# A change to a kernel

A Trainium2 kernel in raw Bass. Each change is traced through the code before it is run; then its result is given, and at the end why.

## The inputs

The reference program's inputs, by name, type and shape:

~~~text
x: float32 [32, 64, 1024]
itok_B_0_15: int32 [32]
L0_cond_weights: float32 [16, 64, 64]
L0_ffn_w_gate: float32 [8, 341, 128]
L0_ffn_w_up: float32 [8, 341, 128]
L0_ffn_w_down: float32 [8, 128, 341]
~~~

## The kernel

This version passes the check below. Parts that the changes do not touch are left out, as marked.

~~~python
from contextlib import ExitStack
import concourse.bass as bass
from concourse import mybir
ALU = mybir.AluOpType
ACT = mybir.ActivationFunctionType
F32 = mybir.dt.float32
F16 = mybir.dt.float16
I32 = mybir.dt.int32
AX = mybir.AxisListType
P = 128
TOK = 256
SUB = TOK // P
TRIPLES = [(1, 2, 3), (1, 4, 5), (1, 7, 6), (2, 4, 6), (2, 5, 7), (3, 4, 7), (3, 6, 5)]
GAM = (1, -1, 1, 1)
TAU = (-1, 1, -1, -1)
G2 = (-1, 1)
T2 = (-1, 1)
def octonion_signs():
    s = {(0, 0): 1}
    for i in range(1, 8):
        s[0, i] = 1
        s[i, 0] = 1
        s[i, i] = -1
    for a, b, c in TRIPLES:
        for x, y in ((a, b), (b, c), (c, a)):
            s[x, y] = 1
            s[y, x] = -1
    return [[s[i ^ k, i] for i in range(8)] for k in range(8)]
RHO = (1, 1, 1, 1, 1, 1, 1, -1)
KAPPA = (1, 1, 1, -1, 1, 1, 1, 1)
F_SIGN = {(0, 0): (1, 1, -1, 1), (0, 1): (1, -1, -1, -1), (1, 0): (-1, 1, 1, -1), (1, 1): (1, 1, -1, -1)}
def parity(n):
    return -1 if bin(n).count("1") % 2 else 1
def weight(*terms):
    return tuple(sorted(terms))
def plan():
    e = octonion_signs()
    part, q, pr, r = {}, {}, {}, {}
    for K in range(4):
        for p in range(4):
            a, b, c, d = e[K][p], e[K][p + 4], e[K + 4][p], e[K + 4][p + 4]
            A = K ^ p
            B = A + 4
            if GAM[K] * a * d == TAU[p]:
                part[K, p] = (A, a)
                r[0, K, p] = (weight((B, b), (A, -a * TAU[p])), p + 4)
                r[1, K, p] = (weight((B, c), (A, -a * GAM[K])), p)
            else:
                part[K, p] = (B, b * TAU[p])
                r[0, K, p] = (weight((A, a), (B, -b * TAU[p])), p)
                r[1, K, p] = (weight((A, d), (B, -b * GAM[K])), p + 4)
    for a in range(2):
        for b in range(2):
            X, Y = part[2 * a, 2 * b], part[2 * a, 2 * b + 1]
            Z, W = part[2 * a + 1, 2 * b], part[2 * a + 1, 2 * b + 1]
            if X[0] == W[0] and G2[a] * X[1] * W[1] == T2[b]:
                q[a, b] = weight(X)
                pr[2 * a, b] = (weight(Y, (X[0], -T2[b] * X[1])), 2 * b + 1)
                pr[2 * a + 1, b] = (weight(Z, (X[0], -G2[a] * X[1])), 2 * b)
            else:
                q[a, b] = weight((Y[0], T2[b] * Y[1]))
                pr[2 * a, b] = (weight(X, (Y[0], -T2[b] * Y[1])), 2 * b)
                pr[2 * a + 1, b] = (weight(W, (Y[0], -G2[a] * Y[1])), 2 * b + 1)
    for K in range(4):
        for h in range(2):
            total = {}
            def add(w, f, i):
                for j, s in w:
                    total[j, i] = total.get((j, i), 0) + s * f
            def add_s(w, f, p):
                add(w, f, p)
                add(w, f * TAU[p], p + 4)
            f = GAM[K] if h else 1
            g = G2[K // 2] if K % 2 else 1
            for b in range(2):
                add_s(q[K // 2, b], f * g, 2 * b)
                add_s(q[K // 2, b], f * g * T2[b], 2 * b + 1)
                add_s(pr[K, b][0], f, pr[K, b][1])
            for p in range(4):
                add(*(r[h, K, p][0], 1, r[h, K, p][1]))
            k = K + 4 * h
            assert {x: v for x, v in total.items() if v} == {(i ^ k, i): e[k][i] for i in range(8)}
    return q, pr, r
def down_plan():
    e = octonion_signs()
    corr = {}
    for h in range(2):
        for v in range(2):
            for K in range(4):
                for p in range(4):
                    j = K ^ p
                    given = RHO[K + 4 * h] * KAPPA[p + 4 * v] * F_SIGN[h, v][j] * sum(
                        parity(K & r) * parity(j & r) * parity(p & r) for r in range(4)) // 4
                    if given != e[K + 4 * h][p + 4 * v]:
                        assert (h, v, p) not in corr
                        corr[h, v, p] = (K, weight((j + 4 * (h ^ v), 8 * e[K + 4 * h][p + 4 * v])))
            assert sorted(corr[h, v, p][0] for p in range(4)) == [0, 1, 2, 3]
    return corr
def build(nc, x, cond, cond_w, w_gate, w_up, w_down, out):
    NB, C, D = x.shape
    H8, D8 = w_gate.shape[1], w_gate.shape[2]
    NT = NB * C // TOK
    BPT = TOK // C
    assert D8 == P and D == 8 * P and 2 * C == P and w_down.shape == (8, P, H8)
    WIN = [0, P, H8 - P]
    DUP = 2 * P - WIN[2]
    NQ = len(WIN)
    CHUNKS = [(K, w) for w in range(NQ) for K in range(4)]
    NC = len(CHUNKS)
    NU = NC // 2
    NR = 2 * NQ
    NOP = 14
    HALF = D // 2
    TOP = float(2 ** 12)
    Y_AFTER = {2: 0, 4: 1, 6: 2, 8: 3}
    Y_AFTER_FIRST = {6: 0, 7: 1, 8: 2, 9: 3}
    TURN_AFTER = {1: 0, 3: 1, 5: 2}
    Y_MAX_AFTER, Y_CHAIN_AFTER = 9, 10
    BACK_AFTER = (5, 7)
    LAST_OF_DVE = (1, 3)
    LAST_OF_POOL = tuple(k for k in range(NR) if k not in LAST_OF_DVE)
    G_AFTER = 9
    POOL_SLOTS = (5, 7)
    Y_PIECES = [slice(8, 14), slice(0, 4), slice(4, 8)]
    wq, wpr, wr = plan()
    corr = down_plan()
    slots = {weight((j, 1)): j for j in range(8)}
    for w in [*wq.values(), *(v[0] for v in wpr.values()), *(v[0] for v in wr.values())]:
        slots.setdefault(w, len(slots))
    NSLOT = len(slots)
    xr = x.rearrange("b c t -> (b c) t")
    outr = out.rearrange("b c t -> (b c) t")
    with ExitStack() as ctx:
        def sb(name, shape, dt):
            return ctx.enter_context(nc.sbuf_tensor(name, shape, dt))
        def sem(name):
            return ctx.enter_context(nc.semaphore(name))
        table = [sb("gate_table", [P, NSLOT, NQ, P], F16), sb("up_table", [P, NSLOT, NQ, P], F16)]
        down_u = sb("down_u", [P, NQ, 2, 4, 2, P], F16)
        down_c = sb("down_c", [P, NQ, 2, 4, 2, P], F16)
        y_op = sb("y_op", [P, NOP, 2, TOK], F16)
        y_f = sb("y_f", [P, NOP, TOK], F32)
        h_op = sb("h_op", [P, NC, 2, 2, TOK], F16)
        z_op = sb("z_op", [P, NR, 2, 4, TOK], F16)
        h_f = sb("h_f", [P, NC, 2, TOK], F32)
        h_pairs = sb("h_pairs", [P, 2, 2, TOK], F32)
        z_f = sb("z_f", [P, 4, TOK], F32)
        x_in = sb("x_in", [P, SUB, D], F32)
        o_sb = sb("o_sb", [P, SUB, D], F32)
        cond_bd = sb("cond_bd", [P, SUB, P], F32)
        q_sb = sb("q_sb", [P, 2, TOK], F32)
        p_sb = sb("p_sb", [P, 2, TOK], F32)
        g_sb = sb("g_sb", [P, 2, 2, TOK], F32)
        u_sb = sb("u_sb", [P, 2, TOK], F32)
        ud_sb = sb("ud_sb", [P, 2, 2, P], F32)
        wd_sb = sb("wd_sb", [P, 2, 2, 2, P], F32)
        ident = sb("ident", [P, P], F16)
        ones = sb("ones", [P, P], F32)
        ones_w2 = sb("ones_w2", [P, P], F32)
        idx_sb = sb("idx_sb", [1, NB], I32)
        small = sb("small", [P, 64], F32)
        ps = ctx.enter_context(nc.psum_tensor("ps", [P, 8, 512], F32))
        h_op_f32 = h_op[:].rearrange("p a b c t -> p (a b c t)").bitcast(F32)
        z_op_f32 = z_op[:].rearrange("p a b c t -> p (a b c t)").bitcast(F32)
        h_f_flat = h_f[:].rearrange("p a b t -> p (a b t)")
        raw_n = NQ * 8 * P
        raw = [h_op_f32[:, 0:raw_n].rearrange("p (w j d) -> p w j d", w=NQ, j=8),
               h_op_f32[:, raw_n:2 * raw_n].rearrange("p (w j d) -> p w j d", w=NQ, j=8)]
# ... lines 169 to 176 left out
        def col(n, w=1):
            return small[:, n:n + w]
# ... lines 179 to 183 left out
        gate_scale, up_scale = col(21), col(22)
        h_max1, h_all, h_pow, h_down, h_up, down_scale = col(23), col(24), col(25), col(26), col(27), col(28)
        warm = col(29)
        h_max = col(32, NC)
        Q_BANK, Y_BANK = 6, 7
        def bank_r(s, m):
            return ps[:, 3 * s + m, :].rearrange("p (h t) -> p h t", h=2)
        def bank_pr(s):
            return ps[:, 3 * s + 2, :].rearrange("p (m t) -> p m t", m=2)
        bank_q = ps[:, Q_BANK, :].rearrange("p (m t) -> p m t", m=2)
        def bank_y(T, r):
            n = [Y_BANK, 0, 1, 2][r] if isinstance(T, int) and T == 0 else Y_BANK
            return ps[:, n, :].rearrange("p (i t) -> p i t", i=2)
        total = ps[:, Q_BANK, 0:1]
        def bank_t(n):
            return ps[:, n, :].bitcast(F16).rearrange("p (j d) -> p j d", j=8)
        def down_banks(s):
            return {"c0": ps[:, 3 * s, :].rearrange("p (k o) -> p k o", k=4),
                    "c1": ps[:, 3 * s + 1, :].rearrange("p (k o) -> p k o", k=4),
                    "u0": ps[:, 3 * s + 2, :].rearrange("p (r h o) -> p r h o", r=2, h=2),
                    "u1": ps[:, Q_BANK + s, :].rearrange("p (r h o) -> p r h o", r=2, h=2)}
        gate_loaded = [sem(f"gate_loaded_{w}") for w in range(NQ)]
# ... lines 206 to 228 left out
        down_g_ready_dve = sem("down_g_ready_dve")
        y_done = sem("y_done")
        y_copied = sem("y_copied")
        y_summed = sem("y_summed")
        y_max_ready = sem("y_max_ready")
        y_all_ready = sem("y_all_ready")
        y_chain = sem("y_chain")
        ffn_scales_set = sem("ffn_scales_set")
        y_hi_ready = sem("y_hi_ready")
        y_ready = sem("y_ready")
        q_done = sem("q_done")
        q_copied = sem("q_copied")
        products = sem("products")
        p_ready = sem("p_ready")
        g_ready = sem("g_ready")
        u_ready = sem("u_ready")
        silu_ready = sem("silu_ready")
        h_ready = sem("h_ready")
        h_max_ready = sem("h_max_ready")
        h_max1_ready = sem("h_max1_ready")
        h_all_ready = sem("h_all_ready")
        reduce_due = sem("reduce_due")
        h_chain = sem("h_chain")
        down_scale_ready = sem("down_scale_ready")
        h_hi_ready = sem("h_hi_ready")
        h_lo_ready = sem("h_lo_ready")
        pairs_ready = sem("pairs_ready")
        z_ready = sem("z_ready")
        z_ready_last = sem("z_ready_last")
        pairs_ready_last = sem("pairs_ready_last")
        z_hi_ready = sem("z_hi_ready")
        z_lo_ready = sem("z_lo_ready")
        parts_read = sem("parts_read")
        last_c_done = sem("last_c_done")
        last_u1_done = sem("last_u1_done")
        down_done = sem("down_done")
        ud_ready = sem("ud_ready")
        wd_ready = sem("wd_ready")
        c_added = sem("c_added")
        w_added = sem("w_added")
        o_ready = sem("o_ready")
        def rows_of(T):
            if isinstance(T, int) and T == NT - 1:
                return h_f_flat[:, 0:SUB * D].rearrange("p (s t) -> p s t", s=SUB)
            return o_sb[:]
        def round_buffer(T, k):
            if isinstance(T, int) and T == NT - 1 and k > 0:
                return x_in[:, k - 1].rearrange("p (r t) -> p r t", r=4) if k < 3 else y_f[:, 4 * k - 12:4 * k - 8]
            return z_f[:]
        def pair_up(eng, add, pairs, k):
            w, v = divmod(k, 2)
            for r0 in range(2):
                signs = [KAPPA[2 * a + 1 + 4 * v] * parity(r0) for a in range(2)]
                a_runs = [(slice(0, 2), signs[0])] if signs[0] == signs[1] else [
                    (slice(a, a + 1), signs[a]) for a in range(2)]
                for a, sign in a_runs:
                    c = 4 * w + 2 * a.start
                    n = a.stop - a.start
                    op = add(pairs[:, a, r0, :], h_f[:, c:c + 2 * n - 1:2, v, :],
                             h_f[:, c + 1:c + 2 * n:2, v, :], sign)
            return op
        def finish_round(add, dst, pairs):
            add(dst[:, 0:2], pairs[:, 0], pairs[:, 1], 1)
            return add(dst[:, 2:4], pairs[:, 0], pairs[:, 1], -1)
        def later(T):
            return not isinstance(T, int) or T > 0
        easy = [w for w, n in slots.items() if n >= 8 and len(w) == 2 and w[0][1] > 0]
        by_pool = [easy[-n:] for n in POOL_SLOTS]
        DVE_SLOTS = [NSLOT - 8 - n for n in POOL_SLOTS]
        g_blocks = []
        for (h, v), f in F_SIGN.items():
            for r in range(4):
                r1, r0 = divmod(r, 2)
                terms = [(4 * (h ^ v) + 2 * a + (r0 ^ (f[2 * a] != f[2 * a + 1])), f[2 * a] * (1, parity(r1))[a])
                         for a in range(2)]
                g_blocks.append((down_u[:, :, v, r, h, :], tuple(terms)))
        g_of_dve = [b for b in g_blocks if b[1][0][1] < 0 and b[1][1][1] < 0]
        g_of_pool = [b for b in g_blocks if b not in g_of_dve]
        def back_to_outputs(eng, T, s, r0, halves=range(2)):
            n = SUB * T + s
            if r0 == 0:
                eng.wait_ge(c_added, n + SUB + 1)
                eng.wait_ge(wd_ready, n + SUB + 1)
            o = rows_of(T)[:, s, :].rearrange("p (h a b o) -> p h a b o", h=2, a=2, b=2)
            for h in halves:
                for k0 in range(2):
                    signs = [RHO[4 * h + 2 * k1 + k0] * parity(k0 & r0) for k1 in range(2)]
                    k1_runs = [(slice(0, 2), signs[0])] if signs[0] == signs[1] else [
                        (slice(k1, k1 + 1), signs[k1]) for k1 in range(2)]
                    for k1, sign in k1_runs:
                        dst = o[:, h, k1, k0, :]
                        last = eng.tensor_tensor(dst, dst, wd_sb[:, k1, r0, h, :],
                                                 ALU.add if sign > 0 else ALU.subtract)
            return last
        block = ctx.enter_context(nc.Block())
        @block.sync
        def _(sp):
            def load_x(T):
                if later(T):
                    sp.wait_ge(y_done, 4 * T)
                sp.dma_start(x_in[:], xr[bass.ds(T * TOK, TOK), :].rearrange("(s p) t -> p s t", p=P)
                             ).then_inc(x_loaded, 16)
            def load_cond(T):
                for b in range(BPT):
                    h = b % 2
                    which = sp.value_load(idx_sb[0:1, bass.ds(T * BPT + b, 1)], min_val=0,
                                          max_val=cond_w.shape[0] - 1)
                    sp.dma_start(cond_bd[C * h:C * h + C, b // 2, C * h:C * h + C],
                                 cond_w[bass.ds(which, 1), :, :].rearrange("a c d -> (a c) d")
                                 ).then_inc(cond_loaded, 16)
            def load_residual(T):
                if isinstance(T, int) and T == NT - 1:
                    sp.wait_ge(h_lo_ready, NC * T + 4)
                    sp.wait_ge(z_lo_ready, NR * T + 3)
                elif later(T):
                    sp.wait_ge(out_stored, 16 * SUB * T)
                sp.dma_start(rows_of(T), xr[bass.ds(T * TOK, TOK), :].rearrange("(s p) t -> p s t", p=P)
                             ).then_inc(residual_loaded, 16)
            def store(T, s):
                sp.wait_ge(o_ready, SUB * T + s + 2)
                sp.dma_start(outr[bass.ds(T * TOK + s * P, P), :], rows_of(T)[:, s, :]).then_inc(out_stored, 16)
            sp.dma_start(idx_sb[:], cond.rearrange("(a b) -> a b", a=1)).then_inc(idx_loaded, 16)
            for w in range(NQ):
                sp.dma_start(raw[0][:, w], w_gate[:, WIN[w]:WIN[w] + P, :].rearrange("j o d -> o j d")
                             ).then_inc(gate_loaded[w], 16)
            load_x(0)
            sp.wait_ge(idx_loaded, 16)
            sp.wait_ge(cond_zeroed, 1)
            load_cond(0)
            for w in range(NQ):
                sp.dma_start(raw[1][:, w], w_up[:, WIN[w]:WIN[w] + P, :].rearrange("j o d -> o j d")
                             ).then_inc(up_loaded[w], 16)
            sp.dma_start(raw_down, w_down.rearrange("j o d -> o j d")).then_inc(down_loaded, 16)
            load_x(1)
            load_cond(1)
            sp.wait_ge(transposed, 3 * NQ)
            load_residual(0)
# ... lines 366 to 380 left out
            for h in range(2):
                sp.wait_ge(o_ready, SUB * NT + h + 1)
                sp.dma_start(outr[bass.ds((NT - 1) * TOK + P, P), h * HALF:(h + 1) * HALF],
                             rows_of(NT - 1)[:, 1, h * HALF:(h + 1) * HALF]).then_inc(out_stored, 16)
            sp.wait_ge(out_stored, 16 * (SUB * NT + 1))
        @block.gpsimd
        def _(pool):
# ... lines 388 to 395 left out
            def signed_add(dst, a, b, sign):
                return pool.tensor_tensor(dst, a, b, ALU.add if sign > 0 else ALU.subtract)
            def all_max(T, own_ready, own, everyone, done):
                pool.wait_ge(own_ready, T + 1)
                pool.sem_inc(reduce_due, 1)
                pool.partition_all_reduce(everyone, own, P, bass.bass_isa.ReduceOp.max).then_inc(done, 1)
            def all_max_h(T):
                all_max(T, h_max1_ready, h_max1, h_all, h_all_ready)
            def all_max_y(T):
                all_max(T, y_max_ready, y_max, y_all, y_all_ready)
            def sum_y(T):
                pool.wait_ge(y_copied, 4 * T + 4)
                if later(T):
                    pool.wait_ge(y_ready, 3 * T)
                for lo, hi in ((0, 1), (1, 2), (2, 4)):
                    signed_add(y_f[:, 8 + lo:8 + hi], y_f[:, lo:hi], y_f[:, 4 + lo:4 + hi], TAU[lo]
                               ).then_inc(y_summed, 1)
                pool.wait_ge(y_summed, 5 * T + 3)
                for b in range(2):
                    signed_add(y_f[:, 12 + b], y_f[:, 8 + 2 * b], y_f[:, 9 + 2 * b], T2[b]
                               ).then_inc(y_summed, 1)
            assert TAU[2] == TAU[3]
            def pairs(T, k):
                pool.wait_ge(h_ready, NC * T + 4 * (k // 2) + 4)
                pool.wait_ge(z_ready, NR * T + k + 1)
                pair_up(pool, signed_add, h_pairs, k).then_inc(pairs_ready, 1)
            def finish(T, k):
                pool.wait_ge(pairs_ready, NR * T + k + 1)
                pool.wait_ge(z_lo_ready, NR * T + k + 1)
                finish_round(signed_add, round_buffer(T, k), h_pairs).then_inc(z_ready, 1)
            def round_of_last_tile(k):
                T, i = NT - 1, LAST_OF_POOL.index(k)
                if k == 0:
                    pool.wait_ge(y_done, 4 * NT)
                    pool.wait_ge(y_ready, 3 * NT)
                    pool.wait_ge(z_lo_ready, NR * T + 1)
                pool.wait_ge(z_ready, NR * T + i + 1)
                pair_up(pool, signed_add, h_pairs, k).then_inc(pairs_ready, 1)
                pool.wait_ge(pairs_ready, NR * T + i + 1)
                finish_round(signed_add, round_buffer(T, k), h_pairs).then_inc(z_ready, 1)
            def back(T, s):
                back_to_outputs(pool, T, s, 0).then_inc(w_added, 1)
                pool.wait_ge(w_added, SUB * T + s + 1)
                back_to_outputs(pool, T, s, 1).then_inc(o_ready, 1)
            def first_rounds(T):
                pairs(T, 0)
                finish(T, 0)
                pairs(T, 1)
            def other_rounds(T):
                for k in range(1, NR):
                    finish(T, k)
                    if k + 1 < NR:
                        pairs(T, k + 1)
            def add_terms(dst, get, w):
                (ja, sa), (jb, sb_) = w
                return signed_add(dst, get(ja), get(jb), sb_) if sa > 0 else signed_add(dst, get(jb), get(ja), -1)
            def build_slots(m):
                t = table[m]
                pool.wait_ge(turned, NQ * (m + 1))
                for w in by_pool[m]:
                    add_terms(t[:, slots[w]], lambda j: t[:, j], w).then_inc(slots_by_pool, 1)
            def down_weights():
                pool.wait_ge(turned, 3 * NQ)
                pool.memset(down_t[0:DUP, NQ - 1], 0.0).then_inc(dup_zeroed, 1)
                pool.wait_ge(dup_zeroed, 1)
                for r0 in range(2):
                    signed_add(down_pairs[:, :, r0::2, :], down_t[:, :, 0::2, :], down_t[:, :, 1::2, :],
                               parity(r0)).then_inc(down_paired, 1)
                pool.wait_ge(down_paired, 2)
                for dst, w in g_of_pool:
                    add_terms(dst, lambda j: down_pairs[:, :, j, :], w).then_inc(down_g_ready, 1)
# ... lines 467 to 488 left out
        def _(act):
            def copy_y(T, r):
                act.wait_ge(y_done, 4 * T + r + 1)
                if later(T):
                    act.wait_ge(y_ready, 3 * T)
                act.activation(y_f[:, 2 * r:2 * r + 2, :], bank_y(T, r), ACT.Copy).then_inc(y_copied, 1)
            def y_hi(T, pieces=range(len(Y_PIECES))):
                act.wait_ge(y_chain, 4 * T + 4)
                act.wait_ge(y_summed, 5 * T + 5)
                if later(T):
                    act.wait_ge(products, 3 * NC * T)
                for ops in (Y_PIECES[i] for i in pieces):
                    act.activation(y_op[:, ops, 0, :], y_f[:, ops], ACT.Copy, scale=y_up
                                   ).then_inc(y_hi_ready, 1)
            def h_hi(T, c):
                if c == 0:
                    act.wait_ge(h_chain, 4 * (T + 1))
                    if not (isinstance(T, int) and T == NT - 1):
                        act.wait_ge(down_done, SUB * (T + 1))
                act.activation(h_op[:, c, :, 0, :], h_f[:, c], ACT.Copy, scale=h_up).then_inc(h_hi_ready, 1)
            def z_hi(T, k):
                if not (isinstance(T, int) and T == NT - 1):
                    act.wait_ge(z_ready, NR * T + k + 2)
                elif k in LAST_OF_POOL:
                    act.wait_ge(z_ready, NR * T + LAST_OF_POOL.index(k) + 2)
                else:
                    act.wait_ge(z_ready_last, LAST_OF_DVE.index(k) + 1)
                act.activation(z_op[:, k, 0], round_buffer(T, k), ACT.Copy, scale=h_up).then_inc(z_hi_ready, 1)
            def chunk(T, c):
# ... lines 518 to 527 left out
                if c == 0:
                    act.wait_ge(ffn_scales_set, 2 * (T + 1))
                if c == NC - 1 and not later(T):
                    y_hi(1, range(1))
                act.wait_ge(g_ready, n + 1)
                act.activation(g_sb[:, c % 2], g_sb[:, c % 2], ACT.Silu, scale=gate_scale
                               ).then_inc(silu_ready, 1)
            def copy_down(T, sub_tiles=range(SUB)):
                for s in sub_tiles:
                    if isinstance(T, int) and (T, s) == (NT - 1, SUB - 1):
                        act.wait_ge(last_u1_done, 1)
                    else:
                        act.wait_ge(down_done, SUB * (T + 1) + s + 1)
                    act.wait_ge(down_scale_ready, T + 1)
                    act.wait_ge(wd_ready, SUB * T + s + SUB)
                    act.activation(ud_sb[:], down_banks(s)["u1"], ACT.Copy, scale=down_scale
                                   ).then_inc(ud_ready, 1)
            def turned_out(n, dst, w):
                act.wait_ge(transposed, n + 1)
                act.activation(dst, bank_t(w), ACT.Copy).then_inc(turned, 1)
            def sum_abs(n, src, size, dst):
                if n > 0:
                    act.wait_ge(abs_summed, n)
                act.activation(junk[:, 0:size], src, ACT.Abs, accum_out=dst).then_inc(abs_summed, 1)
# ... lines 552 to 557 left out
            def sum_abs_up(w):
                act.wait_ge(up_loaded[w], 16)
                sum_abs(NQ + w, raw[1][:, w].rearrange("p j d -> p (j d)"), 8 * P, abs_sum[1][:, w:w + 1])
# ... lines 561 to 574 left out
            for c in range(NC):
# ... lines 576 to 582 left out
                if c > max(TURN_AFTER):
                    act.wait_ge(dup_zeroed, 1)
                    n = -(-len(corr) // (NC - max(TURN_AFTER) - 2))
                    i = n * (c - max(TURN_AFTER) - 1)
                    for (h, v, p), (_, w) in list(corr.items())[i:i + n]:
                        (j, eight), = w
                        act.activation(down_c[:, :, v, p, h, :], down_t[:, :, j, :], ACT.Copy, scale=float(eight)
                                       ).then_inc(down_c_ready, 1)
            y_hi(1, range(1, len(Y_PIECES)))
            act.wait_ge(down_c_ready, len(corr))
            act.wait_ge(down_g_ready, len(g_of_pool))
            act.wait_ge(down_g_ready_dve, len(g_of_dve))
            with act.Fori(1, NT - 1) as T:
                for c in range(NC):
# ... lines 597 to 604 left out
            for w in range(NQ):
                if w < NQ - 1:
                    act.wait_ge(parts_read, w + 1)
                else:
                    copy_down(NT - 2, range(1, 2))
                for c in range(4 * w, 4 * w + 4):
# ... lines 611 to 615 left out
        def _(dve):
            counts = (8 * H8 * P,) * 3
            def signed_add(dst, a, b, sign):
                return dve.tensor_tensor(dst, a, b, ALU.add if sign > 0 else ALU.subtract)
            def scales(m):
                dve.wait_ge(total_ready, m + 1)
                for dst, f in ((scale[m], 1.0), (half[m], 0.5), (minus_half[m], -0.5)):
                    dve.tensor_scalar(dst, total, f / counts[m], None, ALU.mult).then_inc(scale_ready, 1)
            def ternary(m, dst, src, part=0):
                dve.wait_ge(scale_ready, 3 * (m + 1))
                dve.tensor_scalar(dst, src, minus_half[m], None, ALU.is_lt).then_inc(compared, 1)
                dve.wait_ge(compared, m + part + 1)
                dve.scalar_tensor_tensor(out=dst, in0=src, scalar=half[m], in1=dst, op0=ALU.is_gt,
                                         op1=ALU.subtract).then_inc(tern_ready, 1)
            def combine(dst, get, w):
                if len(w) == 1:
                    return dve.tensor_scalar(dst, get(w[0][0]), float(w[0][1]), None, ALU.mult)
                (ja, sa), (jb, sb_) = w
                if sa > 0:
                    return signed_add(dst, get(ja), get(jb), sb_)
                if sb_ > 0:
                    return signed_add(dst, get(jb), get(ja), -1)
                return dve.scalar_tensor_tensor(out=dst, in0=get(ja), scalar=-1.0, in1=get(jb), op0=ALU.mult,
                                                op1=ALU.subtract)
            def build_table(m):
                t = table[m]
                dve.wait_ge(turned, NQ * (m + 1))
                for w, s in slots.items():
                    if s >= 8 and w not in by_pool[m]:
                        combine(t[:, s], lambda j: t[:, j], w).then_inc(slots_built, 1)
            def y_scale(T):
                dve.wait_ge(y_copied, 4 * T + 4)
                dve.tensor_reduce(y_max, y_f[:, 0:8, :], AX.XY, ALU.max, apply_absolute_value=True
                                  ).then_inc(y_max_ready, 1)
            def power_of_two(T, all_ready, everyone, pow2, down, up, chain):
                dve.wait_ge(all_ready, T + 1)
                dve.tensor_scalar(everyone, everyone, 2.0 ** -100, None, ALU.max).then_inc(chain, 1)
                dve.wait_ge(chain, 4 * T + 1)
                dve.tensor_scalar(pow2.bitcast(I32), everyone.bitcast(I32), 0x7F800000, None, ALU.bitwise_and
                                  ).then_inc(chain, 1)
                dve.wait_ge(chain, 4 * T + 2)
                dve.tensor_scalar(down, pow2, 1.0 / TOP, None, ALU.mult).then_inc(chain, 1)
                dve.wait_ge(chain, 4 * T + 3)
                dve.reciprocal(up, down).then_inc(chain, 1)
            def y_power(T):
                power_of_two(T, y_all_ready, y_all, y_pow, y_down, y_up, y_chain)
            def h_power(T):
                power_of_two(T, h_all_ready, h_all, h_pow, h_down, h_up, h_chain)
                dve.wait_ge(h_chain, 4 * T + 4)
            def ffn_scales(T):
                dve.wait_ge(y_chain, 4 * T + 4)
                if later(T):
                    dve.wait_ge(h_ready, NC * T)
                dve.tensor_scalar(gate_scale, y_down, scale[0], None, ALU.mult).then_inc(ffn_scales_set, 1)
                dve.tensor_scalar(up_scale, y_down, scale[1], None, ALU.mult).then_inc(ffn_scales_set, 1)
            def y_lo(T, pieces):
                dve.wait_ge(y_chain, 4 * T + 4)
                for i in pieces:
                    ops = Y_PIECES[i]
                    dve.wait_ge(y_hi_ready, 3 * T + i + 1)
                    dve.scalar_tensor_tensor(out=y_op[:, ops, 1, :], in0=y_f[:, ops], scalar=y_up,
                                             in1=y_op[:, ops, 0, :], op0=ALU.mult, op1=ALU.subtract
                                             ).then_inc(y_ready, 1)
            def lo_part(dst, src, hi):
                return dve.scalar_tensor_tensor(out=dst, in0=src, scalar=h_up, in1=hi, op0=ALU.mult,
                                                op1=ALU.subtract)
            def h_lo(T, c):
                dve.wait_ge(h_hi_ready, NC * T + c + 1)
                lo_part(h_op[:, c, :, 1, :], h_f[:, c], h_op[:, c, :, 0, :]).then_inc(h_lo_ready, 1)
            def z_lo(T, k):
                dve.wait_ge(z_hi_ready, NR * T + k + 1)
                lo_part(z_op[:, k, 1], round_buffer(T, k), z_op[:, k, 0]).then_inc(z_lo_ready, 1)
            def split_h(w):
                for c in range(4 * w, 4 * w + 4):
                    h_lo(NT - 1, c)
            def split_z(w):
                for k in range(2 * w, 2 * w + 2):
                    z_lo(NT - 1, k)
            def split_window(w):
                split_h(w)
                split_z(w)
            def round_of_last_tile(k):
                i = LAST_OF_DVE.index(k)
                if i == 0:
                    dve.wait_ge(h_ready, NC * NT)
                    dve.wait_ge(y_done, 4 * NT)
                    dve.wait_ge(y_ready, 3 * NT)
                else:
                    dve.wait_ge(z_ready_last, i)
                pair_up(dve, signed_add, g_sb, k).then_inc(pairs_ready_last, 1)
                dve.wait_ge(pairs_ready_last, i + 1)
                finish_round(signed_add, round_buffer(NT - 1, k), g_sb).then_inc(z_ready_last, 1)
            def add_p(dst, bank, m, K):
                pm = p_sb[:, m:m + 1, :]
                if GAM[K] > 0:
                    return dve.tensor_tensor(dst, bank, pm.broadcast_to([P, 2, TOK]), ALU.add)
                signed_add(dst[:, 0], bank[:, 0], p_sb[:, m], 1)
                return signed_add(dst[:, 1], bank[:, 1], p_sb[:, m], -1)
            def chunk(T, c, with_max):
# ... lines 715 to 718 left out
                if c > 0 or later(T):
                    dve.wait_ge(u_ready, n)
                signed_add(p_sb[:], bank_pr(s), q_sb[:], G2[K // 2] if K % 2 else 1).then_inc(p_ready, 1)
                if later(T):
                    h_lo(T - 1, c)
                dve.wait_ge(p_ready, n + 1)
                dve.wait_ge(products, 3 * n + 2)
                if c >= 2 or later(T):
                    dve.wait_ge(h_ready, n - 1)
                add_p(g_sb[:, s], bank_r(s, 0), 0, K).then_inc(g_ready, 1)
                dve.wait_ge(products, 3 * n + 3)
                if c > 0 or later(T):
                    dve.wait_ge(h_ready, n)
                add_p(u_sb[:], bank_r(s, 1), 1, K).then_inc(u_ready, 1)
                if later(T):
                    if c % 2 == 0:
                        z_lo(T - 1, c // 2)
                    dve.wait_ge(h_lo_ready, n - NC + 1)
                    dve.wait_ge(pairs_ready, NR * (T - 1) + 2 * (c // 4) + 2)
                if c == NC - 1 and not later(T):
                    y_lo(1, range(1))
                dve.wait_ge(silu_ready, n + 1)
                dve.wait_ge(u_ready, n + 1)
                dve.scalar_tensor_tensor(out=h_f[:, c], in0=u_sb[:], scalar=up_scale, in1=g_sb[:, s],
                                         op0=ALU.mult, op1=ALU.mult).then_inc(h_ready, 1)
                if with_max:
                    dve.wait_ge(h_ready, n + 1)
                    dve.tensor_reduce(h_max[:, c:c + 1], h_f[:, c], AX.XY, ALU.max, apply_absolute_value=True
                                      ).then_inc(h_max_ready, 1)
            def h_max_of_chunks(tiles):
                dve.wait_ge(h_max_ready, NC * tiles)
                dve.tensor_reduce(h_max1, h_max, AX.X, ALU.max).then_inc(h_max1_ready, 1)
            def h_max_of_tile(T):
                dve.wait_ge(h_ready, NC * (T + 1))
                dve.tensor_reduce(h_max1, h_f[:], AX.XYZ, ALU.max, apply_absolute_value=True
                                  ).then_inc(h_max1_ready, 1)
            def set_down_scale(T):
                if later(T):
                    dve.wait_ge(wd_ready, SUB * (T + 1))
                dve.tensor_scalar(down_scale, h_down, scale[2], 0.25, ALU.mult, ALU.mult).then_inc(down_scale_ready, 1)
            def add_down(T, s):
                n = SUB * T + s
                banks = down_banks(s)
                if s == 0:
                    dve.wait_ge(residual_loaded, 16 * (T + 1))
                    dve.wait_ge(down_scale_ready, T + 1)
                the_last = isinstance(T, int) and (T, s) == (NT - 1, SUB - 1)
                if the_last:
                    dve.wait_ge(last_c_done, 1)
                else:
                    dve.wait_ge(down_done, n + SUB + 1)
                o = rows_of(T)[:, s, :].rearrange("p (h k o) -> p h k o", h=2, k=4)
                for h in range(2):
                    last = dve.scalar_tensor_tensor(out=o[:, h], in0=banks[f"c{h}"], scalar=down_scale,
                                                    in1=o[:, h], op0=ALU.mult, op1=ALU.add)
                last.then_inc(c_added, 1)
                if the_last:
                    dve.wait_ge(down_done, n + SUB + 1)
                dve.wait_ge(ud_ready, n + SUB + 1)
                dve.wait_ge(o_ready, n + 1)
                for k1 in range(2):
                    last = dve.scalar_tensor_tensor(out=wd_sb[:, k1], in0=banks["u0"], scalar=down_scale,
                                                    in1=ud_sb[:], op0=ALU.mult,
                                                    op1=ALU.subtract if k1 else ALU.add)
                last.then_inc(wd_ready, 1)
            dve.sem_inc(wd_ready, SUB)
            dve.sem_inc(c_added, SUB)
            dve.sem_inc(z_lo_ready, 1)
            dve.sem_inc(o_ready, 1)
            scales(0)
            ternary(0, tern[0], raw[0])
            y_scale(0)
            scales(1)
            ternary(1, tern[1], raw[1])
            y_power(0)
            ffn_scales(0)
            scales(2)
            build_table(0)
            y_lo(0, range(0, 1))
            build_table(1)
            y_lo(0, range(1, len(Y_PIECES)))
            for c in range(NC):
                chunk(0, c, with_max=True)
                if c < NQ:
                    part = slice(P * c, min(P * c + P, H8))
                    ternary(2, tern_down[:, :, part], raw_down[:, :, part], c)
                if c == G_AFTER:
                    dve.wait_ge(down_paired, 2)
                    for dst, w in g_of_dve:
                        combine(dst, lambda j: down_pairs[:, :, j, :], w).then_inc(down_g_ready_dve, 1)
                if c == Y_MAX_AFTER:
                    y_scale(1)
                if c == Y_CHAIN_AFTER:
                    y_power(1)
            ffn_scales(1)
            h_max_of_chunks(1)
            y_lo(1, range(1, len(Y_PIECES)))
            h_power(0)
            set_down_scale(0)
            def back(T, s, r0):
                if r0 == 1:
                    dve.wait_ge(w_added, SUB * T + s + 1)
                back_to_outputs(dve, T, s, r0).then_inc(o_ready if r0 else w_added, 1)
            def tile(T):
                for c in range(NC):
                    chunk(T, c, with_max=False)
                    if c in BACK_AFTER and (not isinstance(T, int) or T > 1):
                        back(T - 2, SUB - 1, BACK_AFTER.index(c))
                    if c == Y_MAX_AFTER:
                        y_scale(T + 1)
                    if c == Y_CHAIN_AFTER:
                        y_power(T + 1)
                ffn_scales(T + 1)
                y_lo(T + 1, range(len(Y_PIECES)))
                h_max_of_tile(T)
                h_power(T)
                add_down(T - 1, 0)
                for r0 in range(2):
                    back(T - 1, 0, r0)
                add_down(T - 1, 1)
                set_down_scale(T)
            tile(1)
            with dve.Fori(2, NT - 1) as T:
                tile(T)
            for c in range(NC):
                chunk(NT - 1, c, with_max=True)
                if c in BACK_AFTER:
                    back(NT - 3, SUB - 1, BACK_AFTER.index(c))
            h_max_of_chunks(2)
            round_of_last_tile(1)
            h_power(NT - 1)
            round_of_last_tile(3)
            add_down(NT - 2, 0)
            split_window(0)
            split_window(1)
            split_h(2)
            split_z(2)
            add_down(NT - 2, 1)
            set_down_scale(NT - 1)
            for r0 in range(2):
                back(NT - 2, 1, r0)
            add_down(NT - 1, 0)
            for r0 in range(2):
                back(NT - 1, 0, r0)
            add_down(NT - 1, 1)
            for h in range(2):
                back_to_outputs(dve, NT - 1, 1, 0, range(h, h + 1)).then_inc(w_added, 1)
                dve.wait_ge(w_added, SUB * NT + h)
                back_to_outputs(dve, NT - 1, 1, 1, range(h, h + 1)).then_inc(o_ready, 1)
        @block.tensor
        def _(pe):
            def sum_abs(m):
                pe.wait_ge(abs_summed, min(3 * m + 3, 7))
                if m < 2:
                    for w in range(NQ):
                        mm = pe.matmul(total, (ones_w2 if w == NQ - 1 else ones)[:], abs_sum[m][:, w:w + 1],
                                       start=(w == 0), stop=(w == NQ - 1))
                else:
                    mm = pe.matmul(total, ones[:], abs_sum[m], start=True, stop=True)
                mm.then_inc(total_ready, 1)
            def turn(m, w, bank):
                pe.wait_ge(tern_ready, m + 1 if m < 2 else 3 + w)
                for j in range(8):
                    src = tern[m][:, w, j, :] if m < 2 else tern_down[:, j, WIN[w]:WIN[w] + P]
                    mm = pe.transpose(bank_t(bank)[:, j, :], src, ident[:])
                mm.then_inc(transposed, 1)
            def y_round(T, r):
                if r == 0:
                    pe.wait_ge(x_loaded, 16 * (T + 1))
                    pe.wait_ge(cond_loaded, 16 * BPT * (T + 1))
                if later(T):
                    pe.wait_ge(y_copied, 4 * T + r)
                for i in range(2):
                    for s in range(SUB):
                        f = P * (2 * r + i)
                        mm = pe.matmul(bank_y(T, r)[:, i, P * s:P * s + P], x_in[:, s, f:f + P], cond_bd[:, s, :],
                                       start=True, stop=True)
                mm.then_inc(y_done, 1)
            def group(dst, m, terms):
                for i, (slot, q, op) in enumerate(terms):
                    for e in range(2):
                        mm = pe.matmul(dst, table[m][:, slot, q, :], y_op[:, op, e, :],
                                       start=(i == 0 and e == 0), stop=(i == len(terms) - 1 and e == 1))
                return mm
            def gate_up(T, c):
# ... lines 904 to 907 left out
                if c % 2 == 0:
                    if later(T) or c > 0:
                        pe.wait_ge(q_copied, u)
                    if c == 0 and later(T):
                        pe.wait_ge(ud_ready, SUB * (T - 1) + 1)
                    for m in range(2):
                        if m == 1 and c == 0 and not later(T):
                            pe.wait_ge(slots_built, sum(DVE_SLOTS))
                            pe.wait_ge(slots_by_pool, sum(POOL_SLOTS))
                        mm = group(bank_q[:, m], m, [(slots[wq[K // 2, b]], q, 12 + b) for b in range(2)])
                    mm.then_inc(q_done, 1)
                if c >= 2 or later(T):
                    pe.wait_ge(p_ready, n - 1)
                if c < 2 and later(T):
                    pe.wait_ge(wd_ready, SUB * (T - 1) + c + 1)
                for m in range(2):
                    mm = group(bank_pr(s)[:, m], m, [(slots[wpr[K, b][0]], q, 8 + wpr[K, b][1]) for b in range(2)])
                mm.then_inc(products, 1)
                if c == 0:
                    pe.wait_ge(y_ready, 3 * T + 3)
                if c < 2 and later(T):
                    pe.wait_ge(c_added, SUB * (T - 1) + c + 1)
                for m in range(2):
                    if c >= 2 or later(T):
                        pe.wait_ge(u_ready if m else g_ready, n - 1)
                    for h in range(2):
                        mm = group(bank_r(s, m)[:, h], m, [(slots[wr[h, K, p][0]], q, wr[h, K, p][1])
                                                           for p in range(4)])
                    mm.then_inc(products, 1)
            def down_products():
                for w in range(NQ):
                    for p in range(4):
                        for v in range(2):
                            for e in range(2):
                                for h in range(2):
                                    yield (2 * w + p // 2, False, f"c{h}", corr[h, v, p][0],
                                           h_op[:, 4 * w + p, v, e], down_c[:, w, v, p, h])
                    for v in range(2):
                        for e in range(2):
                            for r in range(4):
                                yield (2 * w + v, True, f"u{r // 2}", r % 2, z_op[:, 2 * w + v, e, r],
                                       down_u[:, w, v, r])
            products_of_down = list(down_products())
            by_bank = sorted(products_of_down, key=lambda x: ["c0", "c1", "u1", "u0"].index(x[2]))
            window_ends = [i for i, x in enumerate(products_of_down) if i + 1 == len(products_of_down)
                           or products_of_down[i + 1][0] // 2 > x[0] // 2]
            def down(T):
                done = NC * (T + 2) if not isinstance(T, int) else NC * min(T + 2, NT)
                T_int = T if isinstance(T, int) else None
                for s in range(SUB):
                    ordered = by_bank if (T_int, s) == (NT - 1, SUB - 1) else products_of_down
                    first = {bank: next(i for i, x in enumerate(ordered) if x[2] == bank)
                             for bank in ("c0", "c1", "u0", "u1")}
                    last = {x[2]: i for i, x in enumerate(ordered)}
                    banks = down_banks(s)
                    pe.wait_ge(u_ready, done - 1 + s)
                    if isinstance(T, int) and T == NT - 1:
                        pe.wait_ge(wd_ready, SUB * T + s + 1)
                        pe.wait_ge(ud_ready, SUB * T + s + 1)
                        pe.wait_ge(c_added, SUB * T + s + 1)
                    got = None
                    for i, (k, is_z, bank, place, operand, w) in enumerate(ordered):
                        if s == 0 and (k, is_z) != got:
                            got = (k, is_z)
                            if is_z:
                                pe.wait_ge(z_lo_ready, NR * T + k + 2)
                            else:
                                pe.wait_ge(h_lo_ready, NC * T + 2 * k + 2)
                        mm = pe.matmul(banks[bank][:, place], operand[:, P * s:P * s + P], w,
                                       start=(i == first[bank]), stop=(i == last[bank]), skip_group_check=True)
                        if T_int == NT - 2 and s == SUB - 1 and i in window_ends[:-1]:
                            mm.then_inc(parts_read, 1)
                        if ordered is by_bank and i == last["c1"]:
                            mm.then_inc(last_c_done, 1)
                        if ordered is by_bank and i == last["u1"]:
                            mm.then_inc(last_u1_done, 1)
                    mm.then_inc(down_done, 1)
            pe.sem_inc(down_done, SUB)
            pe.wait_ge(ones_set, 4)
            pe.wait_ge(ident_set, 1)
            sum_abs(0)
            for r in range(4):
                y_round(0, r)
            for w in range(NQ):
                turn(0, w, 3 + w)
            pe.wait_ge(scale_ready, 3)
            sum_abs(1)
            pe.wait_ge(scale_ready, 6)
            sum_abs(2)
            pe.wait_ge(y_copied, 4)
            for w in range(NQ):
                turn(1, w, w)
            pe.wait_ge(turned, 2 * NQ)
            pe.wait_ge(slots_built, DVE_SLOTS[0])
            pe.wait_ge(slots_by_pool, POOL_SLOTS[0])
            pe.wait_ge(scale_ready, 9)
            for c in range(NC):
                gate_up(0, c)
                if c in TURN_AFTER:
                    w = TURN_AFTER[c]
                    pe.wait_ge(y_copied, 4)
                    pe.wait_ge(turned, 2 * NQ + w)
                    turn(2, w, Y_BANK)
                if c in Y_AFTER_FIRST:
                    pe.wait_ge(turned, 3 * NQ)
                    y_round(1, Y_AFTER_FIRST[c])
            pe.wait_ge(down_c_ready, len(corr))
            pe.wait_ge(down_g_ready, len(g_of_pool))
            pe.wait_ge(down_g_ready_dve, len(g_of_dve))
            with pe.Fori(1, NT - 1) as T:
                for c in range(NC):
                    gate_up(T, c)
                    if c in Y_AFTER:
                        if Y_AFTER[c] == 0:
# ... lines 1022 to 1029 left out
_INS = ["x", "itok_B_0_15", "L0_cond_weights", "L0_ffn_w_gate", "L0_ffn_w_up", "L0_ffn_w_down"]
def kernel(**inputs):
# ... lines 1032 to 1037 left out
    for name in _INS:
        a = _np.ascontiguousarray(inputs[name])
        arrays[f"in_{name}_dram"] = a
        args.append(nc.dram_tensor(f"in_{name}_dram", a.shape, _mybir.dt.from_np(a.dtype), kind="ExternalInput").ap())
    args.append(nc.dram_tensor("out_dram", inputs["x"].shape, F32, kind="ExternalOutput").ap())
# ... lines 1043 to 1046 left out
~~~

## The check

Each version is built for the chip and then run in the instruction-level simulator with its race detector on. The run must end, and the outputs must be finite and agree with the reference within bounds. A version can fail by a data race, a semaphore race, a deadlock, NaN or inf, wrong values, a read of memory that it has not written, or a refusal by the build. The simulator fills memory that was never written with NaN and refuses most reads of bytes that still belong to an earlier tile. The race detector takes semaphore waits and drains, with what follows from them, as order. Queue order serves between TensorE's matmuls and transposes, except in the row-tile case below; on another engine it does not order a compute instruction's write after an earlier compute instruction's read, whatever the distance. It also counts as data races, when nothing orders them, two engines on one PSUM bank and 32-partition quadrant, reads included; two matmuls from different row tiles of one tiling mode into one bank and quadrant; and two Pool instructions in which different Q7 cores both read or both write the same 16 partitions, the cores being counted from each operand's start partition. A wait on an engine's compute instruction covers its earlier compute instructions. Most reads of SBUF or PSUM bytes last written under another tensor's name are refused, padding included.

## Change 1, to the kernel above

~~~diff
--- before.py
+++ after.py
@@ -120,7 +120,7 @@
     LAST_OF_DVE = (1, 3)
     LAST_OF_POOL = tuple(k for k in range(NR) if k not in LAST_OF_DVE)
     G_AFTER = 9
-    POOL_SLOTS = (5, 7)
+    POOL_SLOTS = (6, 8)
     Y_PIECES = [slice(8, 14), slice(0, 4), slice(4, 8)]
     wq, wpr, wr = plan()
     corr = down_plan()
@@ -271,6 +271,10 @@
             if isinstance(T, int) and T == NT - 1:
                 return h_f_flat[:, 0:SUB * D].rearrange("p (s t) -> p s t", s=SUB)
             return o_sb[:]
+        def wd_of(T, s):
+            if isinstance(T, int) and (T, s) == (NT - 2, SUB - 1):
+                return g_sb[:].rearrange("p a r (h o) -> p a r h o", h=2)
+            return wd_sb[:]
         def round_buffer(T, k):
             if isinstance(T, int) and T == NT - 1 and k > 0:
                 return x_in[:, k - 1].rearrange("p (r t) -> p r t", r=4) if k < 3 else y_f[:, 4 * k - 12:4 * k - 8]
@@ -317,7 +321,7 @@
                         (slice(k1, k1 + 1), signs[k1]) for k1 in range(2)]
                     for k1, sign in k1_runs:
                         dst = o[:, h, k1, k0, :]
-                        last = eng.tensor_tensor(dst, dst, wd_sb[:, k1, r0, h, :],
+                        last = eng.tensor_tensor(dst, dst, wd_of(T, s)[:, k1, r0, h, :],
                                                  ALU.add if sign > 0 else ALU.subtract)
             return last
         block = ctx.enter_context(nc.Block())
@@ -775,9 +779,12 @@
                 if the_last:
                     dve.wait_ge(down_done, n + SUB + 1)
                 dve.wait_ge(ud_ready, n + SUB + 1)
-                dve.wait_ge(o_ready, n + 1)
+                if isinstance(T, int) and (T, s) == (NT - 2, SUB - 1):
+                    dve.wait_ge(z_ready_last, len(LAST_OF_DVE))
+                else:
+                    dve.wait_ge(o_ready, n + 1)
                 for k1 in range(2):
-                    last = dve.scalar_tensor_tensor(out=wd_sb[:, k1], in0=banks["u0"], scalar=down_scale,
+                    last = dve.scalar_tensor_tensor(out=wd_of(T, s)[:, k1], in0=banks["u0"], scalar=down_scale,
                                                     in1=ud_sb[:], op0=ALU.mult,
                                                     op1=ALU.subtract if k1 else ALU.add)
                 last.then_inc(wd_ready, 1)
@@ -962,7 +969,8 @@
                     banks = down_banks(s)
                     pe.wait_ge(u_ready, done - 1 + s)
                     if isinstance(T, int) and T == NT - 1:
-                        pe.wait_ge(wd_ready, SUB * T + s + 1)
+                        if ordered is products_of_down:
+                            pe.wait_ge(wd_ready, SUB * T + s + 1)
                         pe.wait_ge(ud_ready, SUB * T + s + 1)
                         pe.wait_ge(c_added, SUB * T + s + 1)
                     got = None
@@ -973,6 +981,8 @@
                                 pe.wait_ge(z_lo_ready, NR * T + k + 2)
                             else:
                                 pe.wait_ge(h_lo_ready, NC * T + 2 * k + 2)
+                        if ordered is by_bank and i == last["c1"] + 1:
+                            pe.wait_ge(wd_ready, SUB * T + s + 1)
                         mm = pe.matmul(banks[bank][:, place], operand[:, P * s:P * s + P], w,
                                        start=(i == first[bank]), stop=(i == last[bank]), skip_group_check=True)
                         if T_int == NT - 2 and s == SUB - 1 and i in window_ends[:-1]:
~~~

### Trace

1. Hunks in order.
   - `POOL_SLOTS` goes from (5, 7) to (6, 8). This touches `by_pool`, `DVE_SLOTS`, and the counts waited on for `slots_built` and `slots_by_pool`.
   - `wd_of(T, s)` is new: `g_sb` viewed as [P,2,2,2,128] for (NT-2, 1), else `wd_sb`.
   - `back_to_outputs` reads through `wd_of`.
   - `add_down` for (NT-2, 1) writes `g_sb`, waits `z_ready_last >= 2`, and drops `o_ready >= n + 1`.
   - `down(NT-1)`, s = 1: the `wd_ready` wait moves from the top to the first matmul after the last `c1`.

2. Does `easy` hold eight weights? If not, `easy[-8:]` is short and `slots_by_pool >= 14` never arrives. The `r` weights of `plan()` by hand:
   - K=0 gives (0+,4-), (0+,4+), (1+,5-), (1+,5+), (2-,6-), (2-,6+), (3-,7-), (3-,7+).
   - K=1 adds (3+,7+) and (2+,6-).
   - K=2 adds (2+,6+) and (1-,5+).
   - K=3 adds (3+,7-) and (1-,5-).

   The first sign is positive in eight of them: 0+4-, 0+4+, 1+5-, 1+5+, 3+7+, 2+6-, 2+6+, 3+7-. The `pr` weights can only add more, so both slices are full. Pool posts 6 + 8 = 14.

3. Do the DVE counts follow? `build_table(m)` skips `by_pool[m]` and posts NSLOT-8-n increments, which is `DVE_SLOTS[m]`. PE waits `DVE_SLOTS[0]`, `POOL_SLOTS[0]`, then both sums. Each slot has one writer. `add_terms` handles sa > 0 with one `tensor_tensor`, legal on Pool in SBUF. This hunk closes.

4. Shape of the new buffer: `g_sb` is [P,2,2,256] F32, and splitting 256 into (2,128) matches `wd_sb` [P,2,2,2,128]. The write `wd_of(T, s)[:, k1]` is [P,2,2,128], the same shape as `banks["u0"]` and `ud_sb`. No space is added, and the operand is SBUF output with one PSUM input.

5. Who uses `g_sb` before that write? `round_of_last_tile(1)` and `(3)` on DVE write it with `pair_up` and read it in `finish_round`, which posts `z_ready_last`. The new wait for 2 covers both. ACT's Silu on the last chunk precedes `silu_ready`, then `h_ready`, and `round_of_last_tile(1)` waits `h_ready >= NC * NT`. After the write, `back(NT-2, 1, 0)` waits `wd_ready >= 2(NT-2)+1+3 = 2*NT`. The counter starts at 2 and the write makes it exactly 2*NT. The bytes are safe.

6. PE's moved wait. Order `by_bank` is c0, c1, u1, u0. For s = 1, c0 and c1 are banks 3 and 4, whose last reader posts `c_added`; the wait `c_added >= 2*NT` stays at the top. u1 is bank 7, read by ACT, covered by `ud_ready`. u0 is bank 5, read by `add_down(NT-2, 1)`; `wd_ready >= 2*NT` now comes before the first u1 and so before u0. For s = 0, `ordered is products_of_down` keeps the early wait. Closed. There is no cycle: `wd_ready = 2*NT` comes from an `add_down` that needs only `down(NT-2)`.

7. What did the dropped wait order besides `wd_sb`? For n = 2(NT-2)+1 it asked for `o_ready >= 2NT-2`. The initial increment is 1 and each finished `back` adds 1, so this meant that `back(NT-2, 0)` was complete. In the DVE tail the calls are `add_down(NT-2, 0)`, the splits, `add_down(NT-2, 1)`, `set_down_scale(NT-1)`, `back(NT-2, 1, r0)`. No DVE call makes `back(NT-2, 0)`, although `tile` makes it for earlier tiles. Pool has its own `back(T, s)`, and the counts can close only if Pool runs it for (NT-2, 0). The call itself lies in the omitted lines 467 to 488.

8. `w_added` then has two producers at the tail. With b = 2(NT-2), it stands at b after all earlier backs. Pool's `back` posts b+1 after r0 = 0 and then waits `w_added >= b+1`. DVE's `back(NT-2, 1, 0)` also posts one. Formerly DVE could not reach that post until Pool had posted `o_ready`. Now DVE may post first, and Pool's wait for b+1 can be met by DVE's increment instead of its own.

9. `o_ready` has the same trouble. It is b+1 before the two backs. SP's `store(NT-2, 0)` waits `o_ready >= b+2`, if called as defined (its call is in an omitted part). DVE's `back(NT-2, 1, 1)` waits `w_added >= b+2`, which covers Pool's r0 = 0 half only. DVE's post to `o_ready` can precede Pool's r0 = 1 finish, so the store of row 0 could leave while Pool still updates `o_sb[:, 0]`.

10. Does another wait restore the order?
    - `down_done` comes from PE, whose printed waits are on DVE and ACT values.
    - `ud_ready` comes from ACT after `wd_ready`, which DVE posts.
    - `z_ready_last`, `c_added` and `wd_ready` are DVE's own.
    - `set_down_scale(NT-1)` waits `wd_ready` only.
    - `split_z(2)` waits `z_hi_ready` for k = 4 and 5, which needs Pool's rounds 4 and 5.

    The last would order Pool's back only if it stood before one of those rounds on the Pool queue. With the back there, the dropped wait would have been nearly free and the second buffer pointless. The place is unseen. `add_down(NT-1, 0)` waits `o_ready >= 2NT-1`, but that follows both DVE posts.

11. Are the data rows disjoint? Pool works on `o_sb[:, 0]` with `wd_sb`, DVE on `o_sb[:, 1]` with `g_sb`. The direct accesses do not collide, so the counters are the first fault. Before `add_down(NT-1, 0)` rewrites `wd_sb`, the total 2NT-1 needs all backs, so that reuse is covered.

12. Forecast: the slot counts, the `g_sb` reuse and PE's moved wait close. The removed `o_ready` wait also serialised Pool's and DVE's increments of `w_added` and `o_ready`. Without it, Pool's wait for b+1 can be satisfied by either engine, a semaphore race that should be reported ahead of the possible data race on the store. The remaining doubt is the unseen position of Pool's `back(NT-2, 0)`.

Verdict before the run: it fails with a semaphore race (chance of passing: 24 in 100).

### Result

The version failed with a semaphore race.

~~~text
SemaphoreRace: DVE (I-2677) increments semaphore 167:w_added from 13 to 14 and is not ordered after Pool (I-677)'s wait for it >= 13, which can be met by Pool (I-675) (incremented it to 13) and also by this update: on hardware the wait may pass after either.
~~~

## Trying a fix

Step 8 found it: b = 12 and NT = 8, so Pool's wait for `w_added` >= 13 (I-677) can count DVE I-2677. DVE's two backs need Pool's finished back, `o_ready` >= 14, first; waiting after `set_down_scale(NT - 1)` keeps `add_down` early and also mends step 9.

~~~diff
--- before.py
+++ after.py
@@ -863,4 +863,5 @@
             add_down(NT - 2, 1)
             set_down_scale(NT - 1)
+            dve.wait_ge(o_ready, SUB * (NT - 1))
             for r0 in range(2):
                 back(NT - 2, 1, r0)
~~~

Pool's post of `o_ready` to 14 follows its wait on `w_added`, so DVE's posts to both counters come after it. The count is reachable: it is the value of the dropped wait, asked for later, and Pool's back needs only `add_down(NT - 2, 0)`. The early writes go to `g_sb`, and `c_added` and `wd_ready` have DVE as sole producer. A fault in the left-out tail is the remaining, smaller risk. Chance of passing: 88 in 100.

The patched version passed the check.

The run bears out the cause. The patch cures the fault and keeps the early write to `g_sb`, but gives up any overlap of DVE's `back(NT - 2, 1, r0)` with Pool's back. Separate counters for these backs would be another place to mend. The patched version was not run on a chip. "Pool's back needs only `add_down(NT - 2, 0)`" says too much: its place on Pool's queue is left out.

## Why change 1 failed

The deciding rule lies behind the message, which names its first half: a second increment that could also meet a wait must be ordered after that wait, or after the increments that the wait counted. Before the change `dve.wait_ge(o_ready, n + 1)` in `add_down` gave that order, though it was written to guard `wd_sb`.

Harm on a chip is possible: by the printed `store`, row block 0 can be released too early (not run; the store's call is left out). The Trainium skill describes engines as synchronised only through semaphores.

The trace in hindsight. The forecast was right. Steps 7 and 8 decided it, and both hold. Recounted: eight `easy` weights from the `r` terms, `wd_ready` 2NT = 16, `o_ready` 2NT-1 = 15. Steps 7, 9 and 10 rested on left-out lines: Pool's call of the back, SP's call of `store`, and the back's place on Pool's queue. Step 10 argued that place from the purpose of the second buffer, a guess. Step 6 says too much where the `add_down` that makes `wd_ready` 2NT "needs only `down(NT-2)`": it also waits for `ud_ready` and `z_ready_last`, and stands on DVE's queue after `split_z(2)`, which needs Pool's rounds. Step 10 is too broad on PE, whose printed waits also include Pool's `slots_by_pool` and `down_g_ready`; neither is posted by the back. The result settles that Pool runs this back and that nothing orders DVE's post after Pool's wait. Step 9's early store was not seen in a run; the patched version orders it by the same added wait.

To carry over. When a wait is dropped, for instance because a buffer was doubled, list every semaphore that more than one engine increments afterwards. For each wait on it, check that any increment the wait was not meant to count is ordered after that wait, or after the increments that it counts.
